# A change to a kernel

A Trainium2 kernel in raw Bass. Each change is traced through the code before it is run; then its result is given, and at the end why.

## The inputs

From the reference program:

~~~python
kernel_name = 'mk_seq_postln_d4_jaxref_r8_ac17f0'
~~~

The reference program's inputs, by name, type and shape:

~~~text
L0_attn_x: float32 [8, 256, 128]
L0_attn_ig_w: float32 [8, 16, 16]
L0_attn_ig_b: float32 [8, 16]
L0_attn_ag_w: float32 [8, 16, 16]
L0_attn_ag_b: float32 [8, 16]
L0_attn_a_param: float32 [128]
L0_ffn_wqkv: float32 [2, 128, 1536]
L0_ffn_q_scale: float32 [2, 64]
L0_ffn_k_scale: float32 [2, 64]
L0_ffn_wo: float32 [2, 512, 128]
L0_ffn_ln_g: float32 [2, 128]
L0_ffn_ln_b: float32 [2, 128]
L0_ffn_w1: float32 [2, 128, 682]
L0_ffn_b1: float32 [2, 682]
L0_ffn_w2: float32 [2, 341, 128]
L0_ffn_b2: float32 [2, 128]
L1_attn_W_in: float32 [128, 512]
L1_attn_conv_w: float32 [256, 1, 4]
L1_attn_conv_b: float32 [256]
L1_attn_W_xproj: float32 [256, 33]
L1_attn_w_dt: float32 [256]
L1_attn_b_dt: float32 [256]
L1_attn_A_log: float32 [256, 16]
L1_attn_D_param: float32 [256]
L1_attn_W_out: float32 [256, 128]
L1_ffn_w_router: float32 [128, 32]
L1_ffn_w_gate: float32 [32, 128, 128]
L1_ffn_w_up: float32 [32, 128, 128]
L1_ffn_w_down: float32 [32, 128, 128]
L2_attn_la_wqs: float32 [16, 128, 64]
L2_attn_la_wks: float32 [16, 128, 64]
L2_attn_la_wvs: float32 [16, 128, 64]
L2_attn_la_pw: float32 [1024, 128]
L2_attn_la_pb: float32 [128]
L2_attn_la_g: float32 [128]
L2_attn_la_b: float32 [128]
L2_attn_lf_w1: float32 [128, 512]
L2_attn_lf_b1: float32 [512]
L2_attn_lf_w2: float32 [512, 128]
L2_attn_lf_b2: float32 [128]
L2_attn_lf_g: float32 [128]
L2_attn_lf_b: float32 [128]
L2_attn_sa_wqs: float32 [16, 128, 64]
L2_attn_sa_wks: float32 [16, 128, 64]
L2_attn_sa_wvs: float32 [16, 128, 64]
L2_attn_sa_pw: float32 [1024, 128]
L2_attn_sa_pb: float32 [128]
L2_attn_sa_g: float32 [128]
L2_attn_sa_b: float32 [128]
L2_attn_pf_w1: float32 [128, 512]
L2_attn_pf_b1: float32 [512]
L2_attn_pf_w2: float32 [512, 128]
L2_attn_pf_b2: float32 [128]
L2_attn_pf_g: float32 [128]
L2_attn_pf_b: float32 [128]
L2_ffn_router_w: float32 [8, 128]
L2_ffn_rg: float32 [8, 128, 512]
L2_ffn_ru: float32 [8, 128, 512]
L2_ffn_rd: float32 [8, 512, 128]
L2_ffn_sg: float32 [128, 1024]
L2_ffn_su: float32 [128, 1024]
L2_ffn_sd: float32 [1024, 128]
L3_attn_w_qkv: float32 [128, 384]
L3_attn_w_o: float32 [128, 128]
L3_attn_log_xi: float32 [16]
L3_ffn_weight: float32 [128, 128]
L3_ffn_alpha: float32 [1]
L3_ffn_bias: float32 [128]
~~~

## The kernel

This version passes the check below. Parts that the changes do not touch are left out, as marked.

~~~python
from collections import namedtuple
from contextlib import ExitStack
import numpy as np
import concourse.bass as bass
from concourse import mybir
F32 = mybir.dt.float32
I32 = mybir.dt.int32
BF16 = mybir.dt.bfloat16
ALU = mybir.AluOpType
ACT = mybir.ActivationFunctionType
AX = mybir.AxisListType
P = 128
B, L, D = 8, 256, 128
T = B * L
NT = T // P
TPB = L // P
# ... lines 17 to 19 left out
WIN, LH, LDH = 64, 8, 64
INNER = LH * LDH
# ... lines 22 to 24 left out
QK_SCALE = 8.0
DIN, NS, NCONV = 2 * D, 16, 4
XP = 2 * NS + 1
E1, C1 = 32, (5 * T + 4 * 32 - 1) // (4 * 32)
E2, C2, IR, IS = 8, 5 * T // (4 * 8), 4 * D, 8 * D
SLOTS = E1 * C1
ROW = D + 1
AH, ADK, NL, DI = 16, 64, 32, 512
RH, RDH = 16, 8
def group(**named):
    return namedtuple("Group", named)(**named)
class Signal:
    def __init__(self, sem, per, past=0):
        self.sem, self.per, self.past = sem, per, past
    def at(self, i, c):
        return i * self.per + (self.past + c + 1)
# ... lines 41 to 48 left out
    sem = lambda name: net.for_good.enter_context(nc.semaphore(name))
    net.for_good = ExitStack()
    net.pools = ([sem(f"other_signal_{k}") for k in range(OTHER_SIGNALS)], net.pool)
    net.stage = 0
# ... lines 53 to 66 left out
    for sem in pool:
        sp.sem_inc(sem, 1)
def tables():
    f = np.float32
    out = {"ident": np.eye(P, dtype=f), "ones": np.ones((P, P), f)}
    half = np.arange(0, LDH, 2).astype(f)
    inv = (f(1.0) / f(10000.0) ** (half / f(LDH))).astype(f)
    t = np.arange(L).astype(f)
    fr = np.concatenate([t[:, None] * inv[None]] * 2, -1).astype(f)
    base = ((half + f(0.4 * LDH)) / f(1.4 * LDH)).astype(f)
    power = ((t - L // 2) / f(WIN // 2)).astype(f)
    sc = np.concatenate([base[None] ** power[:, None]] * 2, -1).astype(f)
    sign = np.where(np.arange(LDH) < LDH // 2, f(-1), f(1))
    rope = np.stack([np.cos(fr) * sc, np.sin(fr) * sc * sign, np.cos(fr) / sc, np.sin(fr) / sc * sign], 1)
    out["rope"] = rope.reshape(TPB, P, 4, LDH).transpose(1, 0, 2, 3).astype(f)
# ... lines 82 to 89 left out
    out["pick2"] = (p[:, None] % 8 % 4 == np.arange(4)[None]) * (p[:, None] % LDH < 8).astype(f)
# ... lines 91 to 101 left out
    at, off = {}, 0
    for n, a in tables().items():
        at[n] = (off, a.shape[1])
# ... lines 105 to 107 left out
def norm_dve(dve, s, n, i, y, turned=True):
# ... lines 109 to 122 left out
def norm_apply(dve, s, n, i, y, turned=True):
# ... lines 124 to 126 left out
    if n.keep:
        dve.wait_ge(s.kept.sem, s.kept.at(i, 0))
# ... lines 129 to 132 left out
def norm_pool(pool, s, n, i):
    norm_rstd(pool, s, n, i)
    if n.keep:
        pool.wait_ge(s.xn_ready.sem, s.xn_ready.at(i, 1))
        settle(pool, s)
        pool.tensor_copy(n.x_tok[:, bass.ds(i * L, L)], n.xn[:, :, :].rearrange("p t d -> p (t d)"))\
            .then_inc(s.kept.sem, 1)
# ... lines 140 to 154 left out
def norm_buffers(ctx, nc, net, keep=False, in_psum=True):
    sb = lambda name, shape: ctx.enter_context(nc.sbuf_tensor(net.name(name), shape, F32))
# ... lines 157 to 169 left out
def stage_recurrence(nc, net, io):
    net.locals, net.gated = [], []
    net.zero_ready = 16 * (SLOTS // 512)
    net.padded = nc.dram_tensor("padded", [SLOTS + 2 * T, ROW], F32, kind="Internal").ap()
    net.by_token = nc.dram_tensor("by_token", [2 * T + SLOTS, D], F32, kind="Internal").ap()
    G, W2 = 4, 2 * L
    with ExitStack() as ctx:
        sb = lambda name, shape: ctx.enter_context(nc.sbuf_tensor(net.name(name), shape, F32))
# ... lines 178 to 192 left out
        tok = lambda g, t: slice(g * W2 + t * P, g * W2 + (t + 1) * P)
        TPG = W2 // P
        H, W = io["L0_attn_ig_w"].shape[0:2]
        width = net.tabs.shape[1]
        by_row = lambda name: io[name].rearrange("h i j -> (h i) j")
        with nc.Block() as block:
            @block.sync
            def _(sp):
                xd = io["L0_attn_x"].rearrange("b (t p) d -> p (b t) d", p=P)
                xt3 = net.x_tok[:, :].rearrange("p (t d) -> p t d", d=D)
                sp.dma_start(net.tabs[:, 0:P], io["tables"][:, 0:P]).then_inc(s.ident_in.sem, 16)
                for g in range(G):
                    sp.dma_start(xt3[:, TPG * g:TPG * (g + 1), :], xd[:, TPG * g:TPG * (g + 1), :]).then_inc(x_in[g].sem, 16)
                sp.dma_start(net.tabs[:, P:width], io["tables"][:, P:width]).then_inc(s.rest_in.sem, 16)
# ... lines 207 to 418 left out
                stats(3)
                invert(3)
HPG = 4
PART = 32
# ... lines 423 to 429 stand in the diff
    return group(hT=sb("hT", [P, 2, L]), qsb=sb("scales", [P, DEPTH, 2, LDH]), rope=sb("rope", [P, DEPTH, TPB, 4, LDH]),
                 sq=sb("squares", [P, 2, INNER]), rc=sb("rot_cos", [P, 2, INNER]), rs=sb("rot_sin", [P, 2, INNER]),
                 rot=sb("rotated", [P, 2, 4, INNER]), ss=sb("sum_sq", [P, 4, LH]), rn=sb("inv_norm", [P, 4, LH]),
# ... lines 433 to 445 stand in the diff
    heads = lambda ap: ap.rearrange("p (h d) -> p h d", d=LDH)
    over_heads = lambda ap: ap.unsqueeze(1).to_broadcast([P, LH, ap.shape[1]])
# ... lines 448 to 454 stand in the diff
        eng.tensor_tensor(rope[:, :, 2 * j, :], tab4[:, :, 2 * j, :], qb(scale), ALU.mult)
        eng.tensor_tensor(rope[:, :, 2 * j + 1, 0:HF], tab4[:, :, 2 * j + 1, 0:HF], qb(scale[:, HF:LDH]), ALU.mult)
        eng.tensor_tensor(rope[:, :, 2 * j + 1, HF:LDH], tab4[:, :, 2 * j + 1, HF:LDH], qb(scale[:, 0:HF]), ALU.mult).then_inc(s.tables.sem, 1)
    def runs(eng, run, mlp):
# ... lines 459 to 463 left out
        run(B - 2, 0, 1, True)
        run(B - 1, 1, 0, True, mlp)
    def on_sync(sp):
        def middle(i, p):
# ... lines 468 to 473 stand in the diff
    def clear(pool):
        pool.memset(hT[:, :, :], 0.0)
        pool.memset(top_parts[:, :, :, :], 0.0)
        pool.memset(v[:, :, 0:2, :, LDH:VW], 1.0)
        pool.tensor_copy(pick[:, :], net.tab("pick2")).then_inc(s.clear.sem, 1)
        pool.wait_ge(net.ld_s, net.ld_s_count)
        table(pool, 1)
    def tables(pool):
        table(pool, 0)
        table(pool, 1)
    def finish_early(pool, q):
        i, m = divmod(q, 4)
        pool.wait_ge(s.turned.sem, s.turned.at(i - 2, m + 1))
# ... lines 487 to 494 left out
        of = heads(rot[:, i, m, :])
        pool.tensor_tensor(of, of, rn[:, m, :].unsqueeze(2).to_broadcast([P, LH, LDH]), ALU.mult).then_inc(s.roped.sem, 1)
    def on_gpsimd(pool):
        def rotate(i, p, t, follows=True):
            if follows:
                pool.wait_ge(s.turned.sem, s.turned.at(i - 2, 2 * t + 2))
# ... lines 501 to 510 left out
            for m in (2 * t, 2 * t + 1):
                pool.wait_ge(s.added.sem, s.added.at(i, m + 1))
                of = heads(rot[:, p, m, :])
                pool.tensor_tensor(of, of, rn[:, m, :].unsqueeze(2).to_broadcast([P, LH, LDH]), ALU.mult).then_inc(s.roped.sem, 1)
# ... lines 515 to 519 left out
        if l == 0:
            for m in range(4):
                first_norms(m)
                if m == 1:
                    for k in range(2):
# ... lines 525 to 527 left out
                        pool.tensor_tensor(of, of, rn[:, k, :].unsqueeze(2).to_broadcast([P, LH, LDH]), ALU.mult).then_inc(s.roped.sem, 1)
# ... lines 529 to 534 left out
    def early_projection(pe, q):
# ... lines 536 to 539 left out
        pe.matmul(O[m % 2], hT[:, i, tok(m // 2)], net.wqkv[l][:, m % 2 * INNER:(m % 2 + 1) * INNER], start=True, stop=True).then_inc(s.qk_ps.sem, 1)
    def on_tensor(pe, mlp):
        w = net.wqkv[l]
        def project(i, p, m, to=None):
# ... lines 544 to 546 left out
            pe.matmul(to, hT[:, p, tok(t)], w[:, j * INNER:(j + 1) * INNER], start=True, stop=True).then_inc(s.qk_ps.sem, 1)
        def values(i, p, t, to=X):
            pe.wait_ge(s.qkT.sem, s.qkT.at(i, t + 3))
            pe.matmul(to[t], hT[:, p, tok(t)], w[:, 2 * INNER:3 * INNER], start=True, stop=True).then_inc(s.v_ps.sem, 1)
        def turn(i, p, m, to=X):
            pe.wait_ge(s.roped.sem, s.roped.at(i, m + 1))
            for c in range(CH):
                last = pe.transpose(to[m % 2][:, tok(c)], rot[:, p, m, tok(c)], ident)
            last.then_inc(s.turned.sem, 1)
        def highest(i, t):
# ... lines 557 to 564 stand in the diff
                    for y in range(2):
                        last = pe.matmul(M[y][at, tok(c)], q16[row(y), c, queries], k16[row(y), c, keys], start=False, stop=(c == CH - 1))
                        if c == CH - 1 and queries.stop == (t + 1) * P:
                            last.then_inc(s.scored.sem, 1)
        def turn_top(i):
            pe.wait_ge(s.top_parts.sem, s.top_parts.at(i, 1))
            for t in range(TPB):
                last = pe.transpose(M[0][:, tok(t)], top_parts[:, t, :, :].rearrange("p y w -> p (y w)"), ident)
            last.then_inc(s.top_ps.sem, 1)
        def shifted(i, p, r):
            if r == 0:
# ... lines 576 to 586 stand in the diff
                    for y in range(2):
                        done = e == 1 and queries.stop == L
                        last = pe.matmul(S[y][:, e * L + queries.start:e * L + queries.stop], kT[row(y), p, c, keys], qT[row(y), p, c, queries],
                                         start=False, stop=done)
                        if done:
                            last.then_inc(s.shifted.sem, 1)
        def mix(i, p, r):
            pe.wait_ge(s.exped.sem, s.exped.at(i, 2 * r + 2))
            if r == 0:
                pe.wait_ge(s.v_mid.sem, s.v_mid.at(i, 32))
            for t in range(TPB):
                if r == 1:
                    pe.wait_ge(s.o_ready.sem, s.o_ready.at(i, t + 1))
                for k in range(HB):
                    h = HB * r + k
                    of, at = prob[:, 2 * r + h % 2, :], (k // 2) * L
# ... lines 603 to 615 left out
        def output(i):
            pe.wait_ge(s.oT_ready.sem, s.oT_ready.at(i, TPB))
            for c in range(CH):
                last = pe.matmul(O[0][:, 0:L], net.wo[l][:, c, :], oT[:, c, :], start=(c == 0), stop=(c == CH - 1))
            last.then_inc(s.y_ready.sem, 1)
        def first_half(i, p):
            for j in range(2):
                pe.wait_ge(s.v_ready.sem, s.v_ready.at(i - 2, j + 1))
                project(i, p, j)
        def run(i, p, ahead, behind, mlp=None):
            shifted(i, p, 0)
            if mlp:
                pe.wait_ge(s.v_ready.sem, s.v_ready.at(B - 1, TPB))
# ... lines 629 to 631 left out
            shifted(i, p, 1)
            if mlp:
                mlp(-1)
            if ahead:
                for j in range(2):
                    if ahead >= 2:
                        pe.wait_ge(s.sind.sem, s.sind.at(i + 2, j + 1))
                    else:
                        pe.wait_ge(s.v_ready.sem, s.v_ready.at(i, j + 1))
# ... lines 641 to 643 left out
            if ahead >= 2:
                for j in range(2):
                    pe.wait_ge(s.qkT.sem, s.qkT.at(i + 1, j + 1))
# ... lines 647 to 652 left out
            if mlp:
                pe.wait_ge(s.exped.sem, s.exped.at(B - 1, 4))
                mlp(0)
            if ahead:
                highest(i + 1, 0)
                for j in range(2):
                    if ahead >= 2:
                        pe.wait_ge(s.sind.sem, s.sind.at(i + 2, j + 3))
                    else:
                        pe.wait_ge(s.qkT.sem, s.qkT.at(i + 1, j + 1))
# ... lines 663 to 669 left out
            if ahead == 3:
                first_half(i + 3, 1 - p)
        if l == 0:
            pe.wait_ge(net.ld_w, net.w_ready)
# ... lines 674 to 679 stand in the diff
            turn(0, 0, 0, S)
            turn(0, 0, 1, S)
            pe.wait_ge(s.sind.sem, s.sind.at(0, 4))
            project(1, 1, 3, own[3])
            highest(0, 0)
            for j in range(2):
                pe.wait_ge(s.qkT.sem, s.qkT.at(0, j + 1))
                turn(0, 0, 2 + j, S)
            highest(0, 1)
            for t in range(TPB):
                values(0, 0, t, S)
# ... lines 691 to 694 left out
            pe.wait_ge(s.v_ready.sem, s.v_ready.at(0, 2))
        else:
# ... lines 697 to 700 left out
            for j in range(2):
                pe.wait_ge(s.qkT.sem, s.qkT.at(0, j + 1))
# ... lines 703 to 705 left out
            for t in range(TPB):
                values(0, 0, t, S)
            turn_top(0)
            for j in range(2):
                pe.wait_ge(s.qkT.sem, s.qkT.at(0, j + 3))
                project(2, 0, j)
            pe.wait_ge(s.v_ready.sem, s.v_ready.at(0, 2))
# ... lines 713 to 725 left out
    def square(act, i, m, of=X):
# ... lines 727 to 734 left out
    def on_scalar(act, mlp):
        def copy_qk16(i, m, of=X):
            act.wait_ge(s.turned.sem, s.turned.at(i, m + 1))
            to = k16 if m % 2 else q16
            act.activation(to[:, :, tok(m // 2)], of[m % 2].rearrange("p (c t) -> p c t", t=P), ACT.Copy).then_inc(s.qk16.sem, 1)
        def copy_qkT(i, p, m, of=X):
            to = kT if m % 2 else qT
            act.activation(to[:, p, :, tok(m // 2)], of[m % 2].rearrange("p (c t) -> p c t", t=P), ACT.Copy).then_inc(s.qkT.sem, 1)
# ... lines 743 to 745 left out
        def copy_v(i, p, t, of=X):
            act.wait_ge(s.v_ps.sem, s.v_ps.at(i, t + 1))
            act.activation(v[:, p, t, :, 0:LDH], heads(of[t]), ACT.Copy).then_inc(s.v_ready.sem, 1)
        def exp(i, r):
            for y in range(2):
                act.wait_ge(s.shifted.sem, s.shifted.at(i, 2 * r + y + 1))
                act.activation(prob[:, 2 * r + y, :], S[y], ACT.Exp, scale=QK_SCALE).then_inc(s.exped.sem, 1)
        def copy_output(i):
            act.wait_ge(s.y_ready.sem, s.y_ready.at(i, 0))
            for t in range(TPB):
                act.wait_ge(s.oT_ps.sem, s.oT_ps.at(i, t + 1))
                act.activation(oT[:, :, tok(t)], O[t].rearrange("p (c t) -> p c t", t=P), ACT.Copy).then_inc(s.oT_ready.sem, 1)
        def top_row_act(i):
            act.wait_ge(s.top_ps.sem, s.top_ps.at(i, 1))
            act.activation(top_row[:, :], M[0][:, 0:L], ACT.Copy, scale=-1.0).then_inc(s.top_row.sem, 1)
# ... lines 761 to 789 left out
        if l == 0:
            act.wait_ge(s.clear.sem, s.clear.at(0, 1))
# ... lines 792 to 803 left out
            copy_qk16(0, 2, S)
            copy_qk16(0, 3, S)
            copy_qkT(0, 0, 2, S)
            copy_qkT(0, 0, 3, S)
            square(act, 1, 2, O)
            copy_v(0, 0, 0, S)
            copy_v(0, 0, 1, S)
# ... lines 811 to 813 left out
        else:
# ... lines 815 to 824 left out
            copy_v(0, 0, 0, S)
            copy_v(0, 0, 1, S)
# ... lines 827 to 833 left out
    def rotate(dve, i, m, bank_of=X):
# ... lines 835 to 837 left out
        of = heads(bank_of[j])
        dve.tensor_tensor(heads(rc[:, j, :]), of, over_heads(rope[:, t, 2 * j, :]), ALU.mult)
        sin = heads(rs[:, j, :])
        dve.tensor_tensor(sin[:, :, 0:HF], of[:, :, HF:LDH], over_heads(rope[:, t, 2 * j + 1, 0:HF]), ALU.mult)
        dve.tensor_tensor(sin[:, :, HF:LDH], of[:, :, 0:HF], over_heads(rope[:, t, 2 * j + 1, HF:LDH]), ALU.mult)\
# ... lines 843 to 845 left out
    def early_rotation(dve, q):
        dve.wait_ge(s.tables.sem, s.tables.at(0, 4))
        rotate(dve, q // 4, q % 4, O)
    def on_vector(dve, mlp):
        def highest(i, t):
            for y in range(2):
                dve.wait_ge(s.scored.sem, s.scored.at(i, 2 * t + y + 1))
                dve.tensor_reduce(top[:, t, y, :], M[y].rearrange("p (c k) -> p c k", c=CH), AX.X, ALU.max).then_inc(s.maxed.sem, 1)
        def split_top(i):
            dve.wait_ge(s.maxed.sem, s.maxed.at(i, 4))
            dve.tensor_copy(top16[:, :, :, :], top[:, :, :, :]).then_inc(s.top16.sem, 1)
            dve.wait_ge(s.top16.sem, s.top16.at(i, 1))
            dve.wait_ge(s.top_ps.sem, s.top_ps.at(i, 0))
            dve.tensor_copy(top_parts[:, :, :, 0:CH], top16[:, :, :, :])
            dve.tensor_tensor(top_parts[:, :, :, CH:2 * CH], top[:, :, :, :], top16[:, :, :, :], ALU.subtract).then_inc(s.top_parts.sem, 1)
        def normalise(i, r):
            of = [O[t][:, 0:HB * VW].rearrange("p (h d) -> p h d", d=VW) for t in range(TPB)]
            for t in range(TPB):
                dve.wait_ge(s.mixed.sem, s.mixed.at(i, 2 * r + t + 1))
                dve.reciprocal(inv[:, 2 * r + t, :], of[t][:, :, LDH]).then_inc(s.row_inv.sem, 1)
                if r == 0 and t == 0:
                    dve.wait_ge(s.oT_ps.sem, s.oT_ps.at(i, 0))
                dve.wait_ge(s.row_inv.sem, s.row_inv.at(i, 2 * r + t + 1))
                half = o[:, t, r * HB * LDH:(r + 1) * HB * LDH]
                dve.tensor_tensor(heads(half), of[t][:, :, 0:LDH], inv[:, 2 * r + t, :].unsqueeze(2).to_broadcast([P, HB, LDH]), ALU.mult)\
                    .then_inc(s.o_ready.sem, 1)
        def add(i):
            dve.wait_ge(s.y_ready.sem, s.y_ready.at(i, 1))
            dve.tensor_tensor(dst[:, bass.ds(i * L, L)], O[0][:, 0:L], src[:, bass.ds(i * L, L)], ALU.add).then_inc(s.x_updated.sem, 1)
        def run(i, p, ahead, behind, mlp=None):
            if ahead >= 2:
                rotate(dve, i + 2, 0)
                rotate(dve, i + 2, 1)
            if mlp:
                mlp(-2)
            if behind:
                add(i - 1)
            if mlp:
                mlp(-1)
            if ahead >= 2:
                rotate(dve, i + 2, 2)
                rotate(dve, i + 2, 3)
            if ahead:
                highest(i + 1, 0)
            normalise(i, 0)
# ... lines 891 to 899 left out
        def scale(m):
# ... lines 901 to 904 left out
            dve.tensor_tensor(of, of, rn[:, m, :].unsqueeze(2).to_broadcast([P, LH, LDH]), ALU.mult).then_inc(s.roped.sem, 1)
        if l == 0:
            dve.wait_ge(net.ld_s, net.ld_s_count)
            table(dve, 0)
            dve.wait_ge(s.tables.sem, s.tables.at(0, 2))
# ... lines 910 to 941 left out
    return group(clear=clear, tables=tables, finish_early=finish_early, early_projection=early_projection, early_shift=early_shift, early_square=early_square,
                 early_rotation=early_rotation, on_sync=on_sync, on_gpsimd=on_gpsimd, on_tensor=on_tensor, on_scalar=on_scalar, on_vector=on_vector,
                 written=written)
# ... lines 945 to 966 left out
def gated_mlp(net, s, r, l, x, final, x_ready):
# ... lines 968 to 974 left out
    tok = lambda t: slice(t * P, (t + 1) * P)
# ... lines 976 to 978 left out
    def clear(pool):
# ... lines 980 to 1141 left out
    return group(clear=clear, gpsimd_turn=gpsimd_turn, tensor_turn=tensor_turn, scalar_turn=scalar_turn, vector_turn=vector_turn,
                 written=written, banks_free=banks_free, TURNS=TURNS)
def first_layer(nc, net, io):
    with ExitStack() as ctx:
        sb = lambda name, shape: ctx.enter_context(nc.sbuf_tensor(net.name(name), shape, F32))
        sb16 = lambda name, shape: ctx.enter_context(nc.sbuf_tensor(net.name(name), shape, BF16))
        rooms = local_rooms(sb, sb16)
# ... lines 1149 to 1155 stand in the diff
        att0 = local_attention(net, s_att0, rooms, 0, *net.locals[0], None)
        mlp0 = gated_mlp(net, s_mlp0, mlp_rooms, 0, *net.gated[0], att0.written)
        att1 = local_attention(net, s_att1, rooms, 1, *net.locals[1], mlp0.written)
        mlp1 = gated_mlp(net, s_mlp1, mlp_rooms, 1, *net.gated[1], att1.written)
# ... lines 1160 to 1163 left out
        with nc.Block() as block:
            @block.sync
            def _(sp):
                for l in range(DEPTH):
                    for j, nm in enumerate(("L0_ffn_q_scale", "L0_ffn_k_scale")):
# ... lines 1169 to 1181 left out
                with nc.allow_non_contiguous_dma(reason="one number to a row"):
# ... lines 1183 to 1187 left out
            def _(pool):
                att0.clear(pool)
                pool.tensor_scalar(spare[:, :], net.tab("trash")[:, 0:KT], float(2 * T - SLOTS), None, ALU.add).then_inc(s.ids.sem, 1)
                mlp0.clear(pool)
                att0.on_gpsimd(pool)
                att1.tables(pool)
# ... lines 1194 to 1248 left out
def stage_scan(nc, net, io, xc, sz):
    with ExitStack() as ctx:
        sb = lambda name, shape: ctx.enter_context(nc.sbuf_tensor(net.name(name), shape, F32))
# ... lines 1252 to 1255 left out
        CH, PAD = 4, NCONV - 1
# ... lines 1257 to 1290 left out
        tok = lambda t: slice(t * P, (t + 1) * P)
        tiles = lambda i: range(TPB * i, TPB * (i + 1))
        with nc.Block() as block:
# ... lines 1294 to 1346 left out
            def _(pe):
# ... lines 1348 to 1371 left out
                pe.wait_ge(s.clear.sem, s.clear.at(0, 1))
# ... lines 1373 to 1386 left out
                def turn(n):
# ... lines 1388 to 1394 left out
                    last.then_inc(s.turned.sem, 1)
# ... lines 1396 to 1401 left out
                def c_row(n):
# ... lines 1403 to 1407 left out
                    pe.matmul(c_bank[:, 0:L], ident[0:XP, 1 + NS + k:2 + NS + k].to_broadcast([XP, P]), ssm[:, seq(n)], start=True, stop=True).then_inc(s.c_ps.sem, 1)
# ... lines 1409 to 1463 left out
            def _(act):
# ... lines 1465 to 1500 left out
                act.wait_ge(s.clear.sem, s.clear.at(0, 1))
# ... lines 1502 to 1530 left out
                def scale(n):
                    i, k, j = n // NS, n % NS, n // 2
                    act.wait_ge(s.turned.sem, s.turned.at(0, j + 1))
# ... lines 1534 to 1562 left out
            def _(dve):
# ... lines 1564 to 1592 left out
                last.then_inc(s.clear.sem, 1)
# ... lines 1594 to 1609 left out
                def scan(n):
                    dve.wait_ge(s.inject.sem, s.inject.at(0, n + 1))
                    dve.wait_ge(s.decay.sem, s.decay.at(0, n + 1))
                    if n >= R and by_token(n - R):
                        dve.wait_ge(s.turned.sem, s.turned.at(0, (n - R) // 2 + 1))
# ... lines 1615 to 1682 left out
def stage_switch_experts(nc, net, io):
    net.attentions, net.mlps = [], []
    with ExitStack() as ctx:
        sb = lambda name, shape, dt=F32: ctx.enter_context(nc.sbuf_tensor(net.name(name), shape, dt))
        prob, eq = (sb(k, [P, NT, E1]) for k in ("prob", "equal"))
        pre, keep = (sb(k, [P, E1, NT]) for k in ("pre", "keep"))
        hot, hot32 = sb("hot", [P, E1, NT], BF16), net.xw[:, 0:E1 * NT].rearrange("p (e t) -> p e t", e=E1)
        before, ones = (sb(k, [P, P], BF16) for k in ("before", "ones16"))
        top, tot, inv, gate, index, acc, pos, slot, offset = (sb(k, [P, NT]) for k in (
# ... lines 1692 to 1721 left out
        turned = lambda m, j, c: y_flat[:, kept_at(m, j) + c * P:kept_at(m, j) + (c + 1) * P]
# ... lines 1723 to 1731 left out
        with nc.Block() as block:
            def fold(pe, m):
                row = lambda h: slice(ADK * (h % 2), ADK * (h % 2) + ADK)
# ... lines 1735 to 1781 left out
            def _(pe):
                pe.wait_ge(net.ld_w, net.w_ready)
                pe.wait_ge(s.tables.sem, s.tables.at(0, 1))
# ... lines 1785 to 1826 left out
            def _(act):
# ... lines 1828 to 1830 left out
                act.wait_ge(s.shifted.sem, s.shifted.at(0, 1))
                act.activation(prob[:, :, :], prob[:, :, :], ACT.Exp).then_inc(s.exp.sem, 1)
# ... lines 1833 to 1858 left out
            def _(dve):
# ... lines 1860 to 1865 left out
                dve.nop().then_inc(s.tables.sem, 1)
# ... lines 1867 to 1869 left out
                dve.tensor_tensor(prob[:, :, :], logits, wide(top[:, :]), ALU.subtract).then_inc(s.shifted.sem, 1)
# ... lines 1871 to 1972 left out
def attention(net, s, b, w, mask, src, dst, w_res, pb_rows, bias_bank, ready):
# ... lines 1974 to 1980 left out
    U, Z, xs, x_tok, S, A, top, tot, inv = b.U, b.Z, b.xs, b.x_tok, b.S, b.A, b.top, b.tot, b.inv
    st, mv, ve, rstd, xn, y_sb = b.st, b.mv, b.ve, b.rstd, b.xn, b.y_sb
    bank, ident = net.bank, net.tab("ident")
    def items(k, first, last):
        here = [] if last and k + 1 >= K else [("u", k + 1, g) for g in range(5)]
        if not (first and k < 2):
            here.append(("n", k - 2, 0))
        at = 5 * (k + 1) if first and k < 2 else 6 * k + 3 if k < K else 6 * (K - 1) + 4 + k - K
        return [(at + d, *item) for d, item in enumerate(here)]
# ... lines 1990 to 2024 left out
    def on_tensor(pe, scores_free, while_z, while_norm):
# ... lines 2026 to 2034 left out
        def turn(i, first, last):
            for k in range(K):
# ... lines 2037 to 2039 left out
                pe.wait_ge(s.shifted.sem, s.shifted.at(i, k))
# ... lines 2041 to 2043 left out
                last_ins.then_inc(s.scored.sem, 1)
# ... lines 2045 to 2080 left out
    def on_scalar(act, while_norm):
        def turn(i, first, last):
            for k in range(K):
# ... lines 2084 to 2090 left out
                act.wait_ge(s.shifted.sem, s.shifted.at(i, k + 1))
                act.activation(S[:, :, :], S[:, :, :], ACT.Exp, scale=ADK ** -0.5).then_inc(s.exped.sem, 1)
# ... lines 2093 to 2102 left out
    def on_vector(dve):
        def turn(i, first, last):
            for k in range(K + 1 if last else K):
                behind = not (first and k == 0)
                if k < K:
                    scores = bank[2][:, :].rearrange("p (h q) -> p h q", h=AH)
                    dve.wait_ge(s.scored.sem, s.scored.at(i, k + 1))
                    if mask is not None:
                        dve.tensor_tensor(S[:, :, :], scores, mask.unsqueeze(1).to_broadcast([P, AH, NL]), ALU.add).then_inc(s.masked.sem, 1)
# ... lines 2112 to 2115 left out
                    dve.tensor_tensor(S[:, :, :], scores, per_head(top[:, :]), ALU.subtract).then_inc(s.shifted.sem, 1)
                    dve.wait_ge(s.exped.sem, s.exped.at(i, k + 1))
                    dve.tensor_reduce(tot[:, :], S[:, :, :], AX.X, ALU.add).then_inc(s.total.sem, 1)
                    dve.wait_ge(s.total.sem, s.total.at(i, k + 1))
                    dve.reciprocal(inv[:, :], tot[:, :]).then_inc(s.inv.sem, 1)
                    dve.wait_ge(s.inv.sem, s.inv.at(i, k + 1))
                    dve.tensor_tensor(S[:, :, :], S[:, :, :], per_head(inv[:, :]), ALU.mult).then_inc(s.prob.sem, 1)
                    dve.wait_ge(s.prob.sem, s.prob.at(i, k + 1))
                    dve.transpose(A[:, k % 2, :], S[:, :, :].rearrange("p h q -> p (h q)")).then_inc(s.probT.sem, 1)
# ... lines 2125 to 2165 left out
    tok = lambda t: slice(t * P, (t + 1) * P)
# ... lines 2167 to 2332 left out
def second_layer(nc, net, first, between, second, end):
    (w_la, mask_la, src_la, dst_la, load), (w_sa, mask_sa, src_sa, dst_sa, _) = first, second
    with ExitStack() as ctx:
        sb = lambda name, shape: ctx.enter_context(nc.sbuf_tensor(net.name(name), shape, F32))
        K, C = ATT_K, DI // P
        rooms = group(U=sb("U", [P, 2, AH, P]), Z=sb("Z", [P, AH, P]), xs=sb("xs", [P, K, P]), x_tok=sb("x_rows", [P, 2, D]),
                      S=sb("prob", [P, AH, NL]), A=sb("probT", [P, 2, AH * NL]), top=sb("top", [P, AH]), tot=sb("total", [P, AH]), inv=sb("inv", [P, AH]),
# ... lines 2340 to 2347 left out
        counted = {k: v for k, v in s_la._asdict().items() if k not in ("settled", "masked")}
        s_sa = s_la._replace(**{k: v.behind(T // (K * P)) for k, v in counted.items()})._replace(pb_ps=s.pb_ps, pb_rows=s.pb_rows)
        counted = {k: v for k, v in s_lf._asdict().items() if not k.startswith(("end_", "x0_", "z_", "squares"))}
# ... lines 2351 to 2359 left out
        with nc.Block() as block:
# ... lines 2361 to 2373 left out
            def _(pe):
# ... lines 2375 to 2380 left out
                def biases_kept(pe):
                    for kept in (s_la.pb_rows, s_sa.pb_rows, s_lf.b2, s_pf.b2):
                        pe.wait_ge(kept.sem, kept.at(0, 1))
# ... lines 2384 to 2410 left out
def stage_mha(nc, net, w, mask, src, dst, load=()):
# ... lines 2412 to 2417 left out
def stage_top2_experts(nc, net, io):
    with ExitStack() as ctx:
        sb = lambda name, shape, dt=F32: ctx.enter_context(nc.sbuf_tensor(net.name(name), shape, dt))
# ... lines 2421 to 2425 left out
        before, ones = (sb(k, [P, P], BF16) for k in ("before", "ones16"))
        tops, index, pos, slot, offset, acc, share = (sb(k, [P, 2, NT]) for k in ("tops", "index", "pos", "slot", "offset", "acc", "share"))
        gap, inv, rms = (sb(k, [P, NT]) for k in ("gap", "inv", "rms"))
# ... lines 2429 to 2459 left out
        with nc.Block() as block:
# ... lines 2461 to 2471 left out
            def _(pe):
                pe.wait_ge(net.ld_w3, net.w3_ready)
                def count():
                    pe.wait_ge(s.tables.sem, s.tables.at(0, 1))
# ... lines 2476 to 2543 left out
            def _(act):
# ... lines 2545 to 2553 left out
                def shared_expert(first, end):
                    for i in range(first, end):
                        for c in range(SC):
# ... lines 2557 to 2561 left out
                            if i == 1 and c == 0:
                                act.wait_ge(s.shifted.sem, s.shifted.at(0, 1))
# ... lines 2564 to 2599 left out
            def _(dve):
# ... lines 2601 to 2613 left out
                dve.nop().then_inc(s.tables.sem, 1)
# ... lines 2615 to 2636 left out
                def weights():
                    dve.wait_ge(s.rms.sem, s.rms.at(0, 1))
                    dve.tensor_tensor(gap[:, :], gap[:, :], rms[:, :], ALU.mult).then_inc(s.shifted.sem, 1)
# ... lines 2640 to 2738 left out
def decayed_attention_and_ternary(nc, net, io, out):
    with ExitStack() as ctx:
        sb = lambda name, shape: ctx.enter_context(nc.sbuf_tensor(net.name(name), shape, F32))
        sb16 = lambda name, shape: ctx.enter_context(nc.sbuf_tensor(net.name(name), shape, BF16))
        n = norm_buffers(ctx, nc, net)
        W, CH, HR = 32, RH // HPG, RDH // 2
        SPAN = L + P
# ... lines 2746 to 2752 left out
        top, top16 = sb("top", [P, TPB, HPG, CH]), sb16("top16", [P, TPB, HPG, CH])
        top_parts, top_row = sb("top_parts", [P, TPB, HPG, W]), sb16("minus_top", [P, SPAN])
        pick = sb16("pick", [P, CH])
        prob = sb("prob", [P, CH, HPG, SPAN])
        wide, inv = sb("out_wide", [P, CH, L]), sb("inv", [P, TPB, RH])
        o, oT = sb("o", [P, TPB, D]), sb("oT", [P, L])
# ... lines 2759 to 2768 left out
        S, M, X = bank[0:4], bank[4:6], bank[6:8]
# ... lines 2770 to 2772 left out
        row = lambda y: slice(W * y, W * (y + 1))
        tok = lambda t: slice(t * P, (t + 1) * P)
# ... lines 2775 to 2787 left out
        with nc.Block() as block:
# ... lines 2789 to 2864 left out
            def _(pe):
# ... lines 2866 to 2914 left out
                def shifted(i, p, c):
# ... lines 2916 to 3270 left out
def network(nc, io, out):
    at, width = table_layout()
    with ExitStack() as ctx:
        sb = lambda name, shape: ctx.enter_context(nc.sbuf_tensor(name, shape, F32))
        net = Shared()
        net.count = 0
# ... lines 3277 to 3279 left out
        net.name = name
        net.tabs = sb("tabs", [P, width])
        net.tab = lambda n: net.tabs[:, at[n][0]:at[n][0] + at[n][1]]
        net.xT, net.x_tok = sb("xT", [P, T]), sb("x_tok", [P, T])
        net.neghalf, net.eps = sb("neghalf", [P, 64]), sb("eps", [P, 64])
        net.ident16, net.lmask16, net.cmask16 = (ctx.enter_context(nc.sbuf_tensor(k, [P, w], BF16)) for k, w in (
            ("ident16", P), ("lmask16", L + P), ("cmask16", L + P)))
        net.pick16 = ctx.enter_context(nc.sbuf_tensor("pick16", [P, PART], BF16))
        net.bank = [ctx.enter_context(nc.psum_tensor(f"bank{k}", [P, 512], F32)) for k in range(8)]
        sem = lambda name: ctx.enter_context(nc.semaphore(name))
        net.ld_x, net.ld_w, net.ld_moe, net.ld_a, net.out_done = (sem(n) for n in ("ld_x", "ld_w", "ld_moe", "ld_a", "out_done"))
        net.pool = [sem(f"stage_signal_{k}") for k in range(60)]
        net.loads_sp, net.loads_moe = [], []
        net.ld_s, net.ld_s_count = sem("ld_s"), 0
        net.xw = sb("x_work", [P, T])
# ... lines 3295 to 3304 left out
        net.small = lambda key, l: small[key, l][:, :]
        net.w_in, net.w_out, net.w_xproj = sb("w_in", [P, 2 * DIN]), sb("w_out", [P, 2, D]), sb("w_xproj", [P, 2, XP])
        net.conv_w, net.conv_b, net.w_dt = sb("conv_w", [P, 2, NCONV]), sb("conv_b", [P, 2]), sb("w_dt", [1, DIN])
        net.b_dt, net.a_log, net.d_par = sb("b_dt", [P, 2]), sb("a_log", [P, 2, NS]), sb("d_par", [P, 2])
# ... lines 3309 to 3315 left out
        net.w_router = sb("w_router", [P, E1])
        net.loads_sp.append((net.w_router[:, :], io["L1_ffn_w_router"]))
        net.moe_w = [sb(f"moe_w{k}", [P, E1, P]) for k in range(3)]
        net.loads_moe = [(net.moe_w[k][:, :, :], io[nm].rearrange("e h f -> h e f"))
                         for k, nm in enumerate(("L1_ffn_w_gate", "L1_ffn_w_up", "L1_ffn_w_down"))]
        net.moved, net.stored, net.fetched, net.rows_in, net.zeroed = (sem(k) for k in ("moved", "stored", "fetched", "rows_in", "zeroed"))
        net.slots = [nc.dram_tensor(f"slots{k}", [SLOTS + (k + 1) * T, D], F32, kind="Internal").ap() for k in range(2)]
        net.slots_out = [nc.dram_tensor(f"slots_out{k}", [SLOTS, D], F32, kind="Internal").ap() for k in range(2)]
        net.zero = sb("zero", [P, 512])
        net.loads2, net.loads3 = [], []
        net.ld_w2, net.ld_w3, net.moved2, net.fetched2, net.ld_xi, net.ld_t = (
            sem(k) for k in ("ld_w2", "ld_w3", "moved2", "fetched2", "ld_xi", "ld_t"))
        net.stored2 = [sem(f"stored2_{k}") for k in range(2)]
        net.zero_ready = 16 * 2 * (SLOTS // 512)
        first_layer = ExitStack()
        fb = lambda name, shape: first_layer.enter_context(nc.sbuf_tensor(name, shape, F32))
        net.wqkv = [fb(f"wqkv{l}", [P, 3 * INNER]) for l in range(DEPTH)]
        net.wo = [fb(f"wo{l}", [P, INNER // P, D]) for l in range(DEPTH)]
# ... lines 3334 to 3336 left out
        net.gates = [fb(k, [P, P]) for k in ("ig_blocks", "ag_blocks")] + [fb(k, [P, 1]) for k in ("ig_b", "ag_b", "a_par")]
        net.w1 = [fb(f"w1_{l}", [P, 2 * HID]) for l in range(DEPTH)]
        net.w2 = [fb(f"w2_{l}", [P, len(HCH), D]) for l in range(DEPTH)]
# ... lines 3340 to 3343 left out
        net.w_ready = 16 * len(net.loads_sp)
# ... lines 3345 to 3355 left out
        net.router2, net.sg, net.su, net.sd = sb("router2", [P, E2]), sb("sg", [P, IS]), sb("su", [P, IS]), sb("sd", [P, IS // P, D])
# ... lines 3357 to 3372 left out
def second_weights(nc, net, io, scope):
    sb = lambda name, shape: scope.enter_context(nc.sbuf_tensor(name, shape, F32))
    col = lambda ap: ap.rearrange("(c p) -> p c", p=P)
    row = lambda ap: ap.rearrange("(o d) -> o d", o=1)
# ... lines 3377 to 3433 left out
~~~

## The check

Each version is built for the chip and then run in the instruction-level simulator with its race detector on. The run must end, and the outputs must be finite and agree with the reference within bounds. A version can fail by a data race, a semaphore race, a deadlock, NaN or inf, wrong values, a read of memory that it has not written, or a refusal by the build. The simulator fills memory that was never written with NaN and refuses most reads of bytes that still belong to an earlier tile.

## Change 1, to the kernel above

~~~diff
--- before.py
+++ after.py
@@ -423,7 +423,7 @@
 def stage_local_attention(nc, net, io, l, src, dst):
     net.locals.append((src, dst))
 LOCAL_SPEC = ("settled:0 clear:1 tables:4 h_built:1 qk_ps:4 squared:4 sums:4 clipped:4 inv_norm:4 sind:4 added:4 roped:4 "
-              "turned:4 qk16:4 qkT:4 v_ps:2 v_ready:2 v_mid:32 scored:4 maxed:4 top16:1 top_parts:1 top_ps:1 top_row:1 shifted:4 exped:4 "
+              "turned:4 qk16:4 qkT:4 v_ps:2 v_ready:2 v_mid:32 scored:4 maxed:4 top16:1 top_parts:1 top_ps:1 top_row:1 shifted:4 exped:4 swapped:32 "
               "mixed:4 row_inv:4 o_ready:4 oT_ps:2 oT_ready:2 y_ready:1 x_updated:1 ")
 def local_rooms(sb, sb16):
     CH, HB = INNER // P, LH // 2
@@ -433,13 +433,13 @@
                  qT=sb("qT", [P, 2, CH, L]), kT=sb("kT", [P, 2, CH, L]), q16=sb16("q16", [P, CH, L]), k16=sb16("k16", [P, CH, L]),
                  v=sb("v", [P, 2, 3, LH, LDH + 1]), top=sb("top", [P, TPB, 2, CH]), top16=sb16("top16", [P, TPB, 2, CH]),
                  top_parts=sb("top_parts", [P, TPB, 2, LDH]), top_row=sb16("minus_top", [P, L]), pick=sb16("pick", [P, CH]),
-                 prob=sb("prob", [P, 4, 2 * L]), inv=sb("inv", [P, 4, HB]), o=sb("o", [P, TPB, INNER]), oT=sb("oT", [P, CH, L]))
+                 prob=sb("prob", [P, 4, 2 * L]), swapped=sb16("swapped", [P, L]), inv=sb("inv", [P, 4, HB]), o=sb("o", [P, TPB, INNER]), oT=sb("oT", [P, CH, L]))
 def local_attention(net, s, r, l, src, dst, x_ready):
     CH, HF, HB = INNER // P, LDH // 2, LH // 2
     VW = LDH + 1
     hT, rope, sq, rc, rs, rot, ss, rn = r.hT, r.rope[:, l], r.sq, r.rc, r.rs, r.rot, r.ss, r.rn
     qT, kT, q16, k16, v, top, top16 = r.qT, r.kT, r.q16, r.k16, r.v, r.top, r.top16
-    top_parts, top_row, pick, prob, inv, o, oT = r.top_parts, r.top_row, r.pick, r.prob, r.inv, r.o, r.oT
+    top_parts, top_row, pick, prob, swapped, inv, o, oT = r.top_parts, r.top_row, r.pick, r.prob, r.swapped, r.inv, r.o, r.oT
     bank, ident = [b[:, :] for b in net.bank], net.tab("ident")
     X, M, S, O = bank[0:2], bank[2:4], bank[4:6], bank[6:8]
     tab4 = net.tab("rope").rearrange("p (t c d) -> p t c d", t=TPB, c=4)
@@ -448,7 +448,6 @@
     row = lambda y: slice(LDH * y, LDH * (y + 1))
     tok = lambda t: slice(t * P, (t + 1) * P)
     WINDOWS = ((slice(0, P), slice(0, P)), (slice(WIN, WIN + P), slice(P, P + WIN)), (slice(P, L), slice(P + WIN, L)))
-    mask_of = lambda t: net.lmask16[:, tok(t)]
     def table(eng, j):
         qb = lambda x: x.unsqueeze(1).to_broadcast([P, TPB, x.shape[1]])
         scale = r.qsb[:, l, j, :]
@@ -468,6 +467,9 @@
             sp.wait_ge(s.v_ready.sem, s.v_ready.at(i, TPB))
             sp.dma_start(v[0:WIN, p, 2, :, :], v[WIN:P, p, 0, :, :]).then_inc(s.v_mid.sem, 16)
             sp.dma_start(v[WIN:P, p, 2, :, :], v[0:WIN, p, 1, :, :]).then_inc(s.v_mid.sem, 16)
+        if l == 0:
+            for y in range(2):
+                sp.dma_start(swapped[row(y), :], net.lmask16[row(1 - y), 0:L]).then_inc(s.swapped.sem, 16)
         with sp.Fori(0, B // 2) as j:
             middle(2 * j, 0)
             middle(2 * j + 1, 1)
@@ -557,8 +559,11 @@
             pe.wait_ge(s.qk16.sem, s.qk16.at(i, 2 * t + 2))
             if t == 1:
                 pe.wait_ge(s.maxed.sem, s.maxed.at(i, 2))
-            for y in range(2):
-                pe.matmul(M[y], mask_of(t), net.ident16[:, :].unsqueeze(1).to_broadcast([P, CH, P]), start=True, stop=False)
+            for other in range(2):
+                for y in range(2):
+                    keys = M[y].rearrange("p (c k) -> p c k", c=CH)[:, :, row(y ^ other)]
+                    pe.matmul(keys, (swapped if other else net.lmask16)[row(y), tok(t)], net.ident16[row(y), row(y)].unsqueeze(1).to_broadcast([LDH, CH, LDH]),
+                              start=(other == 0), stop=False)
             for c in range(CH):
                 for keys, queries in WINDOWS[t:2 * t + 1]:
                     at = slice(queries.start - t * P, queries.stop - t * P)
@@ -576,11 +581,12 @@
                 pe.wait_ge(s.top_row.sem, s.top_row.at(i, 1))
             for y in range(2):
                 pe.wait_ge(s.exped.sem, s.exped.at(i, r * (y + 1)))
-                pe.matmul(S[y], net.ident16[:, :], net.lmask16[:, 0:L].unsqueeze(1).to_broadcast([P, 2, L]), start=True, stop=False)
-            for e in range(2):
-                c = 2 * r + e
-                for y in range(2):
-                    pe.matmul(S[y][:, e * L:(e + 1) * L], pick[row(y), c:c + 1].to_broadcast([LDH, P]), top_row[row(y), :], start=False, stop=False)
+                pe.matmul(S[y][:, 0:L], pick[row(y), 2 * r:2 * r + 1].to_broadcast([LDH, P]), top_row[row(y), :], start=True, stop=False)
+            for y in range(2):
+                pe.matmul(S[y][:, L:2 * L], pick[row(y), 2 * r + 1:2 * r + 2].to_broadcast([LDH, P]), top_row[row(y), :], start=False, stop=False)
+            for y, of in enumerate((net.lmask16[:, 0:L], swapped[:, :])):
+                for g in range(2):
+                    pe.matmul(S[y][row(g ^ y), :], net.ident16[row(g), row(g)], of[row(g), :].unsqueeze(1).to_broadcast([LDH, 2, L]), start=False, stop=False)
             for e in range(2):
                 c = 2 * r + e
                 for keys, queries in WINDOWS:
@@ -674,6 +680,7 @@
             own = X + O
             for m in range(4):
                 project(0, 0, m, own[m])
+            pe.wait_ge(s.swapped.sem, s.swapped.at(0, 32))
             for m in range(3):
                 pe.wait_ge(s.sind.sem, s.sind.at(0, m + 1))
                 project(1, 1, m, own[m])
@@ -1149,7 +1156,7 @@
         mlp_rooms = gated_rooms(net, sb, rooms.prob)
         s = open_stage(nc, net, prefixed("att_", LOCAL_SPEC) + prefixed("mlp_", MLP_SPEC) + "ids:1")
         s_att0, s_mlp0 = part(s, "att_"), part(s, "mlp_")
-        counted = {k: v for k, v in s_att0._asdict().items() if k not in ("clear", "tables")}
+        counted = {k: v for k, v in s_att0._asdict().items() if k not in ("clear", "tables", "swapped")}
         s_att1 = s_att0._replace(**{k: v.behind(B) for k, v in counted.items()})
         counted = {k: v for k, v in s_mlp0._asdict().items() if not k.startswith("end_") and k not in ("h_clear", "both", "z_ps")}
         s_mlp1 = s_mlp0._replace(**{k: v.behind(1) for k, v in counted.items()})
~~~

### Trace

1. Hunks in order.
 - `LOCAL_SPEC` gains `swapped:32`.
 - `local_rooms` gains `swapped`, bf16 [128, 256], 512 bytes per partition, unpacked in `local_attention`.
 - `mask_of` goes.
 - `on_sync` for l == 0 issues two SBUF to SBUF DMAs into `swapped`, 16 each.
 - `highest` replaces two K=128 mask matmuls on `M[0]`, `M[1]` (banks 2, 3) by four K=64 ones.
 - `shifted` on `S[0]`, `S[1]` (banks 4, 5) puts the pick matmuls first, then four 64x64 mask matmuls.
 - PE waits once on `swapped` in the l == 0 prologue.
 - `counted` excludes `swapped` from `behind(B)`.

2. Semaphore arithmetic. The two DMAs add 32. `at(0, 32)` gives 0*32 + 0 + 32 + 1 = 33. Is the extra 1 reachable? The opening code has `sp.sem_inc(sem, 1)` for each semaphore of a pool, and `v_mid` uses the same form, `s.v_mid.at(i, 32)` after two increments of 16. A base of 1 plus 32 is 33, so the wait demands both DMAs in full. The Trainium skill's DMA page says only the full count shows that the data landed; two DMAs on one semaphore are safe here because the sum of both is awaited.

3. Layer 1. `s_att1` keeps the layer 0 signal because of the exclusion, and `on_sync` issues the `swapped` DMAs only for l == 0. The layer 1 PE code runs later on the same queue, so the single wait covers it. Without the exclusion nothing would wait on it either, so no hang arises.

4. First reader of `swapped`. In the prologue the order is project(0, 0, m) four times, `pe.wait_ge(s.swapped.sem, ...)`, project(1, 1, m), turns, `highest(0, 0)`. The read comes after the wait. Could SP be stuck before its DMAs? They stand before the `Fori` with `middle`, which waits on `v_ready`; nothing in `on_sync` precedes them. The SP lines 1169 to 1181, the call among them, are left out.

5. Source of the DMA: `net.lmask16[row(1 - y), 0:L]`. It must be written before SP issues. The writer is not printed. The printed `clear` for this stage writes `hT`, `top_parts`, `v`, `pick`, not `lmask16`; the tensor is allocated in `network` and its table arrives in the recurrence stage through `rest_in`. That points to a write in the earlier block, but the line is unseen. This stays an open risk.

6. DMA shape. y=0: partitions 0:64 from 64:128; y=1: the reverse. Source and destination are both bf16 [64, 256], one contiguous run per row, partitions in dim 0. No cast, so SP may issue it. All 128 rows of `swapped` are written: swapped[p] = lmask16[p xor 64].

7. `highest` values. The old result was M[y][m, c, k] = lmask16[k, t*128+m]. New, y=0 other=0: lhsT `lmask16[0:64, tok(t)]`, rhs ident rows and columns 0:64 repeated 4 times, output columns k in 0:64 of each of the four blocks; value lmask16[k, ...]. y=0 other=1: lhsT `swapped[0:64]`, which is lmask16[64:128], into columns 64:128. y=1 other=0: rows 64:128 into columns 64:128. y=1 other=1: `swapped[64:128]` = lmask16[0:64] into 0:64. All equal the old values.

8. Operand legality there: lhsT [64, 128], rhs [64, 4, 64] = 256 columns, output [128, 4, 64] = 256 columns stepped inside one bank. Both operands start at partition 64*y. The broadcast applies to SBUF, step 0 in a later dim.

9. Written bits there. Does `start=(other == 0)` on half the columns suffice? The PSUM page says a first matmul clears the bits of the whole 2 KiB bank over the quadrants it writes; M=128 covers all four. The other=1 matmul finds clear bits and overwrites. The later scores, `start=False`, add on set bits in all 512 columns. The other=1 matmul carries no start, so it does not undo the first half.

10. Row tiles in `highest`. M[0] receives only rows 0:64, M[1] only rows 64:128, from the masks as well as from `q16[row(y), ...]`. No bank is shared by two row tiles.

11. `shifted`, waits. For each y the wait `exped.at(i, r*(y+1))` still stands before the first matmul on S[y]; with r=1 it is 1 for y=0 and 2 for y=1. The second pick loop follows both. `top_row` is awaited at r == 0 ahead of the picks. No wait was removed.

12. `shifted`, bits. Pick e=0 with `start=True` writes columns 0:256 and clears the bank. Pick e=1 writes 256:512 with clear bits, so it overwrites. Masks then add over 512 columns, and the scores add after that. Column picks: `2*r` and `2*r+1` match the old `c = 2*r + e`; r=1 gives 2 and 3.

13. `shifted`, mask values. Old: S[y][m, e, q] = lmask16[m, q]. y=0 g=0: partitions 0:64 get lmask16[0:64]; g=1: 64:128. y=1 g=0: partitions `row(1)` = 64:128 get `swapped[0:64]` = lmask16[64:128]; g=1: partitions 0:64 get lmask16[0:64]. Correct. Size is 2*256 = 512 columns, one bank. The sum is reordered: minus top, mask, score; harmless for an additive mask.

14. Row tiles in `shifted`. S[0] is written by tile (0,0) and then (64,64), S[1] by (0,64) and then (64,0). Can they collide? The measured error in the PSUM page is for different row tiles of one tiling mode into one bank and the same quadrant; here g=0 and g=1 name partitions 0:64 and 64:128, disjoint quadrants. AWS's sentence there is stricter: different row tiles may not access one bank at once. A detector built on that sentence would object at `S[0]`, g=0 then g=1.

15. Neighbours with overlapping quadrants. Pick(0, e=1), rows 0:64, writes all of S[0]; mask (0, g=1), rows 64:128, writes S[0] partitions 64:128. Mask (0, g=0) needs the rows pick(0) occupies and starts before mask (0, g=1); the tensor page says matmuls start and end in program order. The score with y=0 needs tile (0,64) free, held by mask (1, g=0), which ends after mask (0, g=1). The score with y=1 comes after mask (1, g=0) likewise. Program order alone does not keep same-quadrant writes from two row tiles apart; here the tiling modes differ, since picks and scores are 64 rows by 128 output partitions and masks 64 by 64, and the measured error is for one tiling mode.

16. Resources. 512 bytes more SBUF in a stage whose total cannot be formed. The local spec now holds 34 signals, plus `ids` and MLP_SPEC. If the 60 pool applies, MLP_SPEC may have 25; it is left out, as is OTHER_SIGNALS. Nothing printed shows an overflow.

17. Weighing. Values, bits and waits hold. The riskiest new access is two row tiles writing one S bank, closed between the masks by the disjoint partitions of `S[y][row(g ^ y), :]` under the bank x quadrant rule, and against the picks and scores by the different tiling mode; a stricter bank check would make it a PSUM conflict. Second is the DMA read of `lmask16`, whose writer is unseen. The forecast is a pass, with a data race as the main alternative.

Verdict before the run: it passes the check (chance of passing: 66 in 100).

### Result

The version passed the check. It also gave the right result on a Trainium2 chip.

## Why change 1 passed

A near version produced NaN or inf:

~~~text
NonfiniteError: dt.float32@bank4_set:[[512, 128], [1, 512]]_acted has 4 nonfinite elements, 0.006103515625%
~~~

From that version to this one (the hunks that bear on the fault; 8 others are left out):

~~~diff
--- before.py
+++ after.py
@@ -31,5 +31,4 @@
 ROW = D + 1
 AH, ADK, NL, DI = 16, 64, 32, 512
-MOST = 3.0e38
 RH, RDH = 16, 8
 def group(**named):
@@ -477,5 +478,4 @@
         pool.memset(top_parts[:, :, :, :], 0.0)
         pool.memset(v[:, :, 0:2, :, LDH:VW], 1.0)
-        pool.tensor_scalar(seen[:, :], net.lmask16[:, 0:L], 0.0, None, ALU.is_ge)
         pool.tensor_copy(pick[:, :], net.tab("pick2")).then_inc(s.clear.sem, 1)
         pool.wait_ge(net.ld_s, net.ld_s_count)
@@ -577,10 +580,12 @@
             if r == 0:
                 pe.wait_ge(s.top_row.sem, s.top_row.at(i, 1))
-            for e in range(2):
-                c = 2 * r + e
-                for y in range(2):
-                    if e == 0:
-                        pe.wait_ge(s.exped.sem, s.exped.at(i, r * (y + 1)))
-                    pe.matmul(S[y][:, e * L:(e + 1) * L], pick[row(y), c:c + 1].to_broadcast([LDH, P]), top_row[row(y), :], start=(e == 0), stop=False)
+            for y in range(2):
+                pe.wait_ge(s.exped.sem, s.exped.at(i, r * (y + 1)))
+                pe.matmul(S[y][:, 0:L], pick[row(y), 2 * r:2 * r + 1].to_broadcast([LDH, P]), top_row[row(y), :], start=True, stop=False)
+            for y in range(2):
+                pe.matmul(S[y][:, L:2 * L], pick[row(y), 2 * r + 1:2 * r + 2].to_broadcast([LDH, P]), top_row[row(y), :], start=False, stop=False)
+            for y, of in enumerate((net.lmask16[:, 0:L], swapped[:, :])):
+                for g in range(2):
+                    pe.matmul(S[y][row(g ^ y), :], net.ident16[row(g), row(g)], of[row(g), :].unsqueeze(1).to_broadcast([LDH, 2, L]), start=False, stop=False)
             for e in range(2):
                 c = 2 * r + e
@@ -593,5 +598,5 @@
                             last.then_inc(s.shifted.sem, 1)
         def mix(i, p, r):
-            pe.wait_ge(s.kept.sem, s.kept.at(i, 2 * r + 2))
+            pe.wait_ge(s.exped.sem, s.exped.at(i, 2 * r + 2))
             if r == 0:
                 pe.wait_ge(s.v_mid.sem, s.v_mid.at(i, 32))
@@ -860,9 +866,4 @@
             dve.tensor_copy(top_parts[:, :, :, 0:CH], top16[:, :, :, :])
             dve.tensor_tensor(top_parts[:, :, :, CH:2 * CH], top[:, :, :, :], top16[:, :, :, :], ALU.subtract).then_inc(s.top_parts.sem, 1)
-        def keep_seen(i, r):
-            for y in range(2):
-                dve.wait_ge(s.exped.sem, s.exped.at(i, 2 * r + y + 1))
-                of = prob[:, 2 * r + y, :].rearrange("p (e q) -> p e q", e=2)
-                dve.scalar_tensor_tensor(of, of, MOST, seen[:, :].unsqueeze(1).to_broadcast([P, 2, L]), ALU.min, ALU.mult).then_inc(s.kept.sem, 1)
         def normalise(i, r):
             of = [O[t][:, 0:HB * VW].rearrange("p (h d) -> p h d", d=VW) for t in range(TPB)]
@@ -885,8 +886,6 @@
             if mlp:
                 mlp(-2)
-            keep_seen(i, 0)
             if behind:
                 add(i - 1)
-            keep_seen(i, 1)
             if mlp:
                 mlp(-1)
~~~

The change reorders and splits how the mask enters `S[y]`, and that is where it could most easily break. `ACT.Exp` with `scale=QK_SCALE` reads both halves of the bank, and the subtracted top is a maximum over seen keys only, because `highest` adds the mask. An unseen score can lie above that top. Only the added mask keeps the exponential finite, and the line that keeps it is `pe.matmul(S[y][row(g ^ y), :], net.ident16[row(g), row(g)], of[row(g), :]...)`. For y = 1, `swapped` undoes the crossed partitions, so every partition m gets `lmask16[m, q]` in both 256-column halves.

The near version had no such matmul in `shifted`. It exponentiated unmasked differences and repaired them later with `ALU.min` against `MOST` and a product with `seen`. With a scale of 8, a difference a little above 11 overflows fp32. The message names bank4, which is `S[0]`, and an `_acted` value: 4 of 128 * 512 = 65536 elements, 0.0061 %. So the activation's own result was non-finite before `keep_seen` could clamp it. That the four were unseen positions is likely; the message does not say. The rule is the check's: NaN or inf in an activation's own result fails. Whether the clamp would have given right values on a chip is not run.

The trace in hindsight. The forecast was right. Step 13 decides it: the new mask matmuls give the same `lmask16[m, q]` as before, with steps 7, 9 and 12 for the maxima and the written bits. It did not name the overflow that the mask prevents. Step 15 is false in "writes all of S[0]": pick e=1 writes columns 256:512 of it, 256 of 512. The tiling-mode argument stands, since the rule goes by bank and quadrant, not by columns. The other counts hold: 33 for the wait, 34 signals, 25 left of 60. Steps 5 and 16 rested on left-out lines; the pass settles the `lmask16` writer, the space and the semaphores. The doubt in step 14 is settled for these disjoint quadrants by the simulator, and the chip run gave the right result.

To carry over. When a change moves or splits the mask added ahead of an exponential whose subtracted maximum covers only seen keys, check that every partition and column of the bank still gets its mask before the activation. A clamp after the exponential does not satisfy a check for inf on the way.
